# A change to a kernel

A Trainium2 kernel in raw Bass for eight cores. Each change is traced through the code before it is run; then its result is given, and at the end why.

## The inputs

From the reference program:

~~~python
kernel_name = 'mk_adj_resnorm_d1_adj_256_132656'
_drawn_inputs = setup_inputs
def setup_inputs(seed: int = 0):
    np.random.seed(seed)
    _w = jnp.asarray
    def _rec_inputs():
        import jax
        import jax.numpy as jnp
        _gk = jax.random.key(seed)
        x = -0.0005207 + 1.001 * jax.random.normal(jax.random.fold_in(_gk, 1), (8192, 256), jnp.float32)
        _w = (1.0 + jnp.arange(8192, dtype=jnp.float32)) ** -0.5
        _w = _w / _w.mean()
        _pij = jnp.clip(0.000488281 * _w[:, None] * _w[None, :], 0.0, 1.0)
        _a = jax.random.uniform(jax.random.fold_in(_gk, 2), (8192, 8192)) < _pij
        adj = _a.astype(jnp.int32)
        return x, adj
    x, adj = _rec_inputs()
    def _L0_gnn_setup():
        import jax, jax.numpy as jnp
        import numpy as np
        N, IN_DIM, OUT_DIM = (8192, 256, 256)
        NEG_INF = -1000000000.0
        key = jax.random.key(seed)
        k1, k2, k3, k4 = jax.random.split(key, 4)
        X = jax.random.normal(k1, (N, IN_DIM), dtype=jnp.float32)
        A = jax.random.randint(k2, (N, N), 0, 2).astype(jnp.int32)
        W_fc = jax.random.normal(k3, (IN_DIM, OUT_DIM), dtype=jnp.float32) * (1.0 / np.sqrt(IN_DIM))
        b_fc = jnp.zeros((OUT_DIM,), dtype=jnp.float32)
        w_att = jax.random.normal(k4, (2 * OUT_DIM,), dtype=jnp.float32) * (1.0 / np.sqrt(2 * OUT_DIM))
        b_att = jnp.zeros((), dtype=jnp.float32)
        return {'X': X, 'A': A, 'W_fc': W_fc, 'b_fc': b_fc, 'w_att': w_att, 'b_att': b_att}
    _L0_gnn_all = _L0_gnn_setup()
    _L0_gnn_in = {k: v for k, v in _L0_gnn_all.items() if k in ('W_fc', 'b_fc', 'w_att', 'b_att', )}
    del _L0_gnn_all
    return {
        "x": x,
        "adj": adj,
        "L0_gnn_W_fc": _L0_gnn_in["W_fc"],
        "L0_gnn_b_fc": _L0_gnn_in["b_fc"],
        "L0_gnn_w_att": _L0_gnn_in["w_att"],
        "L0_gnn_b_att": _L0_gnn_in["b_att"],
    }
def setup_inputs(seed=0):
    import zlib
    import numpy as np
    out = dict(_drawn_inputs(seed))
    spreads = {'L0_gnn_b_fc': (0.0, 0.1)}
    factors = {}
    for name, (base, spread) in spreads.items():
        noise = np.random.default_rng([zlib.crc32(name.encode()), seed]).standard_normal(out[name].shape)
        drawn = base * np.exp(spread * noise) if base else spread * noise
        out[name] = jnp.asarray(drawn.astype(out[name].dtype))
    for name, factor in factors.items():
        out[name] = (out[name] * factor).astype(out[name].dtype)
    return out
~~~

## The kernel

This version passes the check below.

~~~python
from contextlib import ExitStack, contextmanager
from math import e as EULER, log
import numpy as np
import concourse.bass as bass
from concourse import mybir
F32 = mybir.dt.float32
F16 = mybir.dt.float16
BF16 = mybir.dt.bfloat16
I32 = mybir.dt.int32
ALU = mybir.AluOpType
ACT = mybir.ActivationFunctionType
AX = mybir.AxisListType
CORES = 8
P = 128
N = 8192
D = 256
KD = D // P
ATT = 2 * KD
WT_COLS = tuple(ATT + k * (D + 1) for k in range(KD + 1))
E1 = D + 1
GS = E1 + 1
ROWS = N // CORES
HALVES = 2
IT = ROWS // HALVES // P
RT = HALVES * IT
HW = IT * P
JT = 4
NB = N // P // JT
NT = NB * JT
CW = JT * HW
XW = JT * D
SIDE = 384
SEG_BLOCKS = (1, 1, 2, 3, 3, 3, 3)
SEGS = len(SEG_BLOCKS)
SEG_START = tuple(sum(SEG_BLOCKS[:s]) for s in range(SEGS + 1))
LAST_BLOCKS = 3
TRANSPOSE_STEP, PROJECT_STEP = 1, 3
RAW, MSK, GR = 5, 6, 4
CHUNKS = [(b, h) for b in range(NB - LAST_BLOCKS) for h in range(HALVES)]
CHUNKS += [(b, h) for h in range(HALVES) for b in range(NB - LAST_BLOCKS, NB)]
NCH = len(CHUNKS)
AT = {c: n for n, c in enumerate(CHUNKS)}
OPENED = {AT[(b, 0)]: b for b in range(NB)}
PARTS = 2
WARM_UP, WARM_ON, WARM_LAST = 23, 24, 24
SOURCE_SLOT, BIAS_SLOT, SUM_SLOT, FOLD_SLOT, GUARD_SLOT = 6, 19, 9, 25, 27
ROW_LOADS_AFTER = 15
CONSTANTS = 12
EPS = 1e-5
NEG_INF = -1.0e9
SCALE = 2.0 ** 10
TINY = 2.0 ** -60
RANGE_MAX, SCORE_MAX, W_MAX, VAR_MAX = 8.0, 1024.0, 2.0, 1.0e30
G_MAX, G_MIN, G_SRC, G_W, G_CONST, G_RANGE, G_ROWS = range(7)
GUARDS = G_ROWS + RT
def segment_of(b):
    return max(s for s in range(SEGS) if SEG_START[s] <= b)
def score_slot(q):
    s = segment_of(q)
    first, slots = AT[(SEG_START[s - 1], 0)], 2 * SEG_BLOCKS[s - 1]
    return first + max(0, slots - 3 - (SEG_START[s + 1] - 1 - q))
def top_slot(s):
    return score_slot(SEG_START[s + 1] - 1)
SPREAD_AT = (None, 1, 3, 6, 12, 18, 24)
SPREAD_BANK = (0, 0, 1, 4, 5, 6, 7)
SPREADS = {n: s for s, n in enumerate(SPREAD_AT) if s}
TOTAL_PIECES = ((6, 0, SIDE - E1), (7, SIDE - E1, 2 * (SIDE - E1)), (5, 2 * (SIDE - E1), D))
SCORED_IN = {n: [q for q in range(1, NB) if score_slot(q) == n] for n in range(NCH)}
TOP_STARTS = {top_slot(s): s for s in range(1, SEGS)}
def build(nc, x_nodes, adjT, WT, W_b, out):
    with ExitStack() as ctx:
        def sb(name, shape, dt=F32):
            return ctx.enter_context(nc.sbuf_tensor(name, shape, dt))
        def sem(name):
            return ctx.enter_context(nc.semaphore(name))
        x_all = sb("x_all", [P, NT, D])
        G = sb("G", [P, GR * JT, 2, GS], F16)
        raw = sb("raw", [P, RAW, CW], I32)
        mask = sb("mask", [P, MSK, CW], F16)
        xb = sb("xb", [P, RT, D])
        y = sb("y", [P, RT, D])
        Zf = sb("Zf", [P, IT, E1 + 3])
        ZT = sb("ZT", [P, 2, D])
        row_consts = sb("row_consts", [P, KD * D + D + 1])
        att_WT = sb("att_WT", [P, ATT + KD * (D + 1)])
        wcol = sb("wcol", [P, 2 * KD, P])
        wd = sb("wd", [P, D + 1])
        ws = sb("ws", [P, D + 1])
        ones = sb("ones", [P, P])
        ident = sb("ident", [P, P])
        diag = sb("diag", [P, P])
        junk_dve = sb("junk_dve", [P, 2, D], BF16)
        junk_src = sb("junk_src", [P, 2, D], BF16)
        xsum = sb("xsum", [P, JT, D])
        prior = sb("prior", [P, E1])
        s_dst = sb("s_dst", [P, NT])
        s_src = sb("s_src", [P, RT])
        e = sb("e", [P, NT])
        top_part = sb("top_part", [P, SEGS])
        top = sb("top", [P, SEGS])
        shift = sb("shift", [P, 1])
        above = sb("above", [P, NT])
        euler = sb("euler", [P, JT])
        top_drop = sb("top_drop", [P, SEGS])
        rescale = sb("rescale", [P, SEGS])
        guard = sb("guard", [P, G_ROWS])
        limit = sb("limit", [P, G_ROWS])
        within = sb("within", [P, GUARDS])
        held = sb("held", [P, 1])
        wtop = sb("wtop", [P, 4])
        flag = sb("flag", [P, 1], I32)
        rden = sb("rden", [P, RT])
        stats = sb("stats", [P, RT, 6])
        mv = sb("mv", [P, RT, 2])
        var = sb("var", [P, RT])
        rstd = sb("rstd", [P, RT])
        shift_out = sb("shift_out", [P, RT])
        mhalf = sb("mhalf", [P, 1])
        warm = sb("warm", [P, 1])
        warm16 = sb("warm16", [P, P], F16)
        step_bias = sb("step_bias", [P, 1])
        banks = ctx.enter_context(nc.psum_tensor("banks", [P, 8, 512], F32))
        Wsb = row_consts[:, 0:KD * D].rearrange("p (k d) -> p k d", k=KD)
        bx, batt = row_consts[:, KD * D:KD * D + D], row_consts[:, KD * D + D:KD * D + D + 1]
        wt_in = [sem("wt_in0"), sem("wt_in1")]
        consts_in = sem("consts_in")
        raw0_in = [sem("raw0_in0"), sem("raw0_in1")]
        x_in = [sem(f"x_in{b}") for b in range(NB)]
        raw_in = [sem(f"raw_in{s}") for s in range(RAW)]
        warm_set, const_set, ident_set = sem("warm_set"), sem("const_set"), sem("ident_set")
        wcol_set, wvec_mm, wvec_set = sem("wcol_set"), sem("wvec_mm"), sem("wvec_set")
        score_set, src_set = sem("score_set"), sem("src_set")
        top_part_set, diag_set, top_mm, top_set = sem("top_part_set"), sem("diag_set"), sem("top_mm"), sem("top_set")
        shift_set, above_set, drop_set = sem("shift_set"), sem("above_set"), sem("drop_set")
        e_set, rescale_set = sem("e_set"), sem("rescale_set")
        den_hi_set, den_set, hi_set, g_set = sem("den_hi_set"), sem("den_set"), sem("hi_set"), sem("g_set")
        mask0_set, mask_set = sem("mask0_set"), sem("mask_set")
        mm_done, tile_done = sem("mm_done"), sem("tile_done")
        rescaled = [sem("rescaled0"), sem("rescaled1")]
        xsum_set, fold_set, prior_mm, prior_set = sem("xsum_set"), sem("fold_set"), sem("prior_mm"), sem("prior_set")
        xb_set, guard_set, checked = sem("xb_set"), sem("guard_set"), sem("checked")
        held_set, held_mm, flag_set, stored = sem("held_set"), sem("held_mm"), sem("flag_set"), sem("stored")
        class Finish:
            def __init__(self, path):
                self.zf_set, self.rden_set = sem(path + "_zf_set"), sem(path + "_rden_set")
                self.zt_mm, self.zt_set, self.y_mm = sem(path + "_zt_mm"), sem(path + "_zt_set"), sem(path + "_y_mm")
                self.y_set, self.stats_set, self.mv_set = sem(path + "_y_set"), sem(path + "_stats_set"), sem(path + "_mv_set")
                self.var_set, self.rstd_set, self.shift_set = sem(path + "_var_set"), sem(path + "_rstd_set"), sem(path + "_shift_set")
                self.out_dve, self.out_act = sem(path + "_out_dve"), sem(path + "_out_act")
        fast, slow = Finish("fast"), Finish("slow")
        gen_step, gen_raw_used = sem("gen_step"), sem("gen_raw_used")
        gen_raw_in = [sem("gen_raw_in0"), sem("gen_raw_in1")]
        gen_src_mm, gen_max, gen_diff, gen_p = sem("gen_src_mm"), sem("gen_max"), sem("gen_diff"), sem("gen_p")
        gen_mm, gen_diag_set, gen_top_set, gen_stored = sem("gen_mm"), sem("gen_diag_set"), sem("gen_top_set"), sem("gen_stored")
        def mask_made(n, part=PARTS - 1):
            return mask_set, (n - 1) * PARTS + part + 1
        def raw_there(n):
            return raw_in[n % RAW], 16 * (n // RAW + (n % RAW > 0))
        def mask_part(part):
            return slice(part * CW // PARTS, (part + 1) * CW // PARTS)
        def bank(r):
            return banks[:, r, :]
        def side(r):
            return banks[:, r, SIDE:SIDE + P]
        def g_slot(b):
            return G[:, b % GR * JT:(b % GR + 1) * JT, :, :]
        def block_done(b):
            return AT[(b, 1)] + 1
        gen_f32 = mask[:, :, :].rearrange("p s w -> p (s w)").bitcast(F32)
        gen_on, gen_score, gen_diffs = (gen_f32[:, k * CW:(k + 1) * CW] for k in range(3))
        gen_probs = raw[:, 2, :].bitcast(F32)
        gen_src = xsum[:, :, :].rearrange("p t d -> p (t d)")
        gen_rows = G[:, :, :, :].rearrange("p t k c -> p (t k c)").bitcast(F32)
        gen_top, gen_peak = gen_rows[:, 0:HW], gen_rows[:, HW:2 * HW]
        gen_diag = Zf[:, :, :].rearrange("p t c -> p (t c)")[:, 0:HW]
        def transpose_sums(pe, f, r):
            pe.wait_ge(f.zf_set, r + 1)
            for k in range(KD):
                last = nc.tensor.transpose(bank(r)[:, k * P:(k + 1) * P], Zf[:, r % IT, k * P:(k + 1) * P], ident[:, :])
            last.then_inc(f.zt_mm, 1)
        def transposed(act, f, r):
            act.wait_ge(f.zt_mm, r + 1)
            if r >= 2:
                act.wait_ge(f.y_mm, r - 1)
            nc.scalar.activation(ZT[:, r % 2, :], bank(r)[:, 0:D], ACT.Copy).then_inc(f.zt_set, 1)
        def y_bank(r):
            return bank(r)[:, D:2 * D]
        def project(pe, f, r):
            pe.wait_ge(f.zt_set, r + 1)
            for k in range(KD):
                last = nc.tensor.matmul(y_bank(r), ZT[:, r % 2, k * P:(k + 1) * P], Wsb[:, k, :], start=(k == 0), stop=(k == KD - 1))
            last.then_inc(f.y_mm, 1)
        def reciprocal(dve, f, r):
            dve.wait_ge(f.zf_set, r + 1)
            nc.vector.reciprocal(rden[:, r:r + 1], Zf[:, r % IT, D:E1]).then_inc(f.rden_set, 1)
        def residual(dve, f, r):
            dve.wait_ge(f.y_mm, r + 1)
            dve.wait_ge(f.rden_set, r + 1)
            nc.vector.scalar_tensor_tensor(out=y[:, r, :], in0=y_bank(r), scalar=rden[:, r:r + 1],
                                           in1=xb[:, r, :], op0=ALU.mult, op1=ALU.add).then_inc(f.y_set, 1)
        def moments(dve, f, r):
            dve.wait_ge(f.y_set, r + 1)
            nc.vector.bn_stats(stats[:, r, :], y[:, r, :]).then_inc(f.stats_set, 1)
        def deviation(dve, f, r):
            dve.wait_ge(f.stats_set, r + 1)
            nc.vector.bn_aggr(mv[:, r, :], stats[:, r, :]).then_inc(f.mv_set, 1)
        def end_of(dve, f, r):
            residual(dve, f, r)
            moments(dve, f, r)
            deviation(dve, f, r)
        def inverse_deviation(pool, f, r):
            pool.wait_ge(f.mv_set, r + 1)
            nc.gpsimd.tensor_scalar(var[:, r:r + 1], mv[:, r, 1:2], EPS, None, ALU.add).then_inc(f.var_set, 1)
            pool.wait_ge(f.var_set, r + 1)
            nc.gpsimd.tensor_tensor(rstd[:, r:r + 1], var[:, r:r + 1], mhalf[:, :], ALU.pow).then_inc(f.rstd_set, 1)
        def on_act(r):
            return IT <= r < RT - 1
        def mean_shift(pool, f, r):
            pool.wait_ge(f.rstd_set, r + 1)
            nc.gpsimd.tensor_scalar(shift_out[:, r:r + 1], mv[:, r, 0:1], rstd[:, r:r + 1], -1.0, ALU.mult, ALU.mult)\
              .then_inc(f.shift_set, 1)
        def normalise_act(act, f, r):
            act.wait_ge(f.shift_set, r - IT + 1)
            nc.scalar.activation(y[:, r, :], y[:, r, :], ACT.Identity, bias=shift_out[:, r:r + 1],
                                 scale=rstd[:, r:r + 1]).then_inc(f.out_act, 1)
        def normalise_dve(dve, f, r):
            dve.wait_ge(f.rstd_set, r + 1)
            nc.vector.tensor_scalar(y[:, r, :], y[:, r, :], mv[:, r, 0:1], rstd[:, r:r + 1],
                                    ALU.subtract, ALU.mult).then_inc(f.out_dve, 1)
        def store(sp, f, r0, r1, done):
            on_dve = sum(not on_act(r) for r in range(r1))
            if any(not on_act(r) for r in range(r0, r1)):
                sp.wait_ge(f.out_dve, on_dve)
            if r1 > on_dve and any(on_act(r) for r in range(r0, r1)):
                sp.wait_ge(f.out_act, r1 - on_dve)
            sp.dma_start(out[:, r0 * D:r1 * D], y[:, r0:r1, :].rearrange("p r d -> p (r d)")).then_inc(done, 16)
        block = ctx.enter_context(nc.Block())
        @contextmanager
        def general_path(engine, ahead, name):
            again = engine.value_load(flag[0:1, 0:1], min_val=0, max_val=1)
            engine.br_cond(again == 0, name, block.end_bb).branch_hint(ahead)
            with nc.body(name, valid_engines=[engine.engine]):
                yield
                engine.br(block.end_bb)
        @block.sync
        def _(sp):
            ahead = sp.mark_branch_hint_location()
            def load_nodes(q):
                sp.dma_start(x_all[:, q * JT:(q + 1) * JT, :], x_nodes[q].rearrange("p (t d) -> p t d", t=JT))\
                  .then_inc(x_in[q], 16)
            for k, (c0, c1) in enumerate(((0, WT_COLS[1]), (WT_COLS[1], WT_COLS[2]))):
                sp.dma_start(att_WT[:, c0:c1], WT[:, c0:c1]).then_inc(wt_in[k], 16)
            for n, (b, h) in enumerate(CHUNKS):
                if n:
                    for q in SCORED_IN[n]:
                        load_nodes(q)
                if n == RAW:
                    sp.wait_ge(mask0_set, JT)
                elif n > RAW:
                    sp.wait_ge(*mask_made(n - RAW))
                if n == 0:
                    for part in range(2):
                        at = slice(part * CW // 2, (part + 1) * CW // 2)
                        sp.dma_start(raw[:, 0, at], adjT[b, h, :, at]).then_inc(raw0_in[part], 16)
                    for q in SCORED_IN[0]:
                        load_nodes(q)
                else:
                    sp.dma_start(raw[:, n % RAW, :], adjT[b, h]).then_inc(raw_in[n % RAW], 16)
                if n == ROW_LOADS_AFTER:
                    sp.dma_start(row_consts[:, :], W_b).then_inc(consts_in, 16)
            store(sp, fast, 0, IT, stored)
            store(sp, fast, IT, RT - 2, stored)
            store(sp, fast, RT - 2, RT - 1, stored)
            store(sp, fast, RT - 1, RT, stored)
            sp.wait_ge(flag_set, 1)
            sp.wait_ge(stored, 16 * 4)
            with general_path(sp, ahead, "general_sp"):
                for h in range(HALVES):
                    for step in range(2 * NB):
                        n = 2 * NB * h + step
                        if n >= 2:
                            sp.wait_ge(gen_raw_used, n - 1)
                        sp.dma_start(raw[:, n % 2, :], adjT[step % NB, h]).then_inc(gen_raw_in[n % 2], 16)
                store(sp, slow, 0, RT, gen_stored)
                sp.wait_ge(gen_stored, 16)
        @block.gpsimd
        def _(pool):
            ahead = pool.mark_branch_hint_location()
            nc.gpsimd.memset(ones[:, :], 1.0).then_inc(const_set, 1)
            nc.gpsimd.memset(ident[:, :], 0.0).then_inc(const_set, 1)
            pool.wait_ge(const_set, 2)
            nc.gpsimd.affine_select(out=ident[:, :], in_=ident[:, :], compare_op=ALU.not_equal, fill=1.0,
                                    base=0, pattern=[[-1, P]], channel_multiplier=1).then_inc(ident_set, 1)
            nc.gpsimd.memset(step_bias[:, :], -100.0).then_inc(const_set, 1)
            nc.gpsimd.memset(euler[:, :], EULER).then_inc(const_set, 1)
            nc.gpsimd.memset(mhalf[:, :], -0.5).then_inc(const_set, 1)
            nc.gpsimd.memset(prior[:, D:E1], N * TINY).then_inc(const_set, 1)
            for column, bound in ((G_MAX, SCORE_MAX), (G_MIN, SCORE_MAX), (G_SRC, SCORE_MAX),
                                  (G_W, W_MAX), (G_CONST, SCORE_MAX), (G_RANGE, RANGE_MAX)):
                nc.gpsimd.memset(limit[:, column:column + 1], bound).then_inc(const_set, 1)
            pool.wait_ge(const_set, CONSTANTS)
            for s in range(1, SEGS):
                pool.wait_ge(drop_set, s)
                nc.gpsimd.tensor_tensor(rescale[:, s:s + 1], euler[:, 0:1], top_drop[:, s:s + 1], ALU.pow)\
                  .then_inc(rescale_set, 1)
                pool.wait_ge(above_set, s)
                for b in range(SEG_START[s], SEG_START[s + 1]):
                    of_block = slice(b * JT, (b + 1) * JT)
                    nc.gpsimd.tensor_tensor(e[:, of_block], euler[:, :], above[:, of_block], ALU.pow).then_inc(e_set, 1)
            for r in range(RT):
                inverse_deviation(pool, fast, r)
                if on_act(r):
                    mean_shift(pool, fast, r)
            pool.wait_ge(flag_set, 1)
            with general_path(pool, ahead, "general_pool"):
                for h in range(HALVES):
                    pool.wait_ge(gen_top_set, h + 1)
                    nc.gpsimd.partition_all_reduce(gen_peak, gen_top, P, bass.bass_isa.ReduceOp.max).then_inc(gen_max, 1)
                    for r in range(h * IT, (h + 1) * IT):
                        inverse_deviation(pool, slow, r)
                        if on_act(r):
                            mean_shift(pool, slow, r)
        @block.scalar
        def _(act):
            ahead = act.mark_branch_hint_location()
            def exponentials():
                act.wait_ge(shift_set, 1)
                nc.scalar.activation(e[:, 0:JT], s_dst[:, 0:JT], ACT.Exp, bias=shift[:, 0:1]).then_inc(e_set, 1)
            def high(b):
                act.wait_ge(x_in[b], 16)
                act.wait_ge(e_set, b + 1)
                if b >= GR:
                    act.wait_ge(mm_done, block_done(b - GR))
                for t in range(JT):
                    j = b * JT + t
                    nc.scalar.activation(g_slot(b)[:, t, 0, 0:D], x_all[:, j, :], ACT.Copy, scale=e[:, j:j + 1])\
                      .then_inc(hi_set, 1)
            def rescale_high(s):
                act.wait_ge(rescale_set, s)
                act.wait_ge(mm_done, block_done(SEG_START[s] - 1))
                for r in range(IT, RT):
                    nc.scalar.activation(bank(r)[:, 0:E1], bank(r)[:, 0:E1], ACT.Copy, scale=rescale[:, s:s + 1])\
                      .then_inc(rescaled[1], 1)
            def to_mask(n):
                act.wait_ge(*raw_there(n))
                if n >= MSK:
                    act.wait_ge(mm_done, n - MSK + 1)
                for part in range(PARTS):
                    at = mask_part(part)
                    nc.scalar.activation(mask[:, n % MSK, at], raw[:, n % RAW, at], ACT.Sigmoid, bias=step_bias[:, 0:1],
                                         scale=200.0).then_inc(mask_set, 1)
            act.dma_start(x_all[:, 0:JT, :], x_nodes[0].rearrange("p (t d) -> p t d", t=JT)).then_inc(x_in[0], 16)
            act.wait_ge(const_set, CONSTANTS)
            nc.scalar.activation(warm[:, :], step_bias[:, :], ACT.Exp)
            exponentials()
            high(0)
            for n, (b, h) in enumerate(CHUNKS):
                if n:
                    to_mask(n)
                if n in OPENED and b and b in SEG_START:
                    rescale_high(segment_of(b))
                if n + 1 in OPENED:
                    high(OPENED[n + 1])
                if n == NCH - 2:
                    for r in range(2):
                        transposed(act, fast, r)
            for r in range(2, RT):
                transposed(act, fast, r)
            for r in range(IT, RT - 1):
                normalise_act(act, fast, r)
            act.wait_ge(flag_set, 1)
            with general_path(act, ahead, "general_act"):
                for n in range(HALVES * NB):
                    act.wait_ge(gen_diff, n + 1)
                    if n:
                        act.wait_ge(gen_mm, n)
                    nc.scalar.activation(gen_probs, gen_diffs, ACT.Exp).then_inc(gen_p, 1)
                    if n % NB == NB - 1:
                        rows = range(n // NB * IT, (n // NB + 1) * IT)
                        for r in rows:
                            transposed(act, slow, r)
                        for r in rows:
                            if on_act(r):
                                normalise_act(act, slow, r)
        @block.vector
        def _(dve):
            ahead = dve.mark_branch_hint_location()
            def scores(q):
                dve.wait_ge(x_in[q], 16)
                if q:
                    dve.wait_ge(wvec_set, 1)
                    vector = wd[:, 0:D]
                else:
                    dve.wait_ge(wvec_mm, 1)
                    vector = bank(6)[:, 0:D]
                for t in range(q * JT, (q + 1) * JT):
                    if t >= 2:
                        dve.wait_ge(score_set, t - 1)
                    nc.vector.tensor_tensor_reduce(out=junk_dve[:, t % 2, :], in0=x_all[:, t, :], in1=vector, scale=1.0,
                                                   scalar=0.0, op0=ALU.mult, op1=ALU.add,
                                                   accum_out=s_dst[:, t:t + 1]).then_inc(score_set, 1)
            def start_top(s):
                dve.wait_ge(score_set, SEG_START[s + 1] * JT)
                nc.vector.tensor_reduce(top_part[:, s:s + 1], s_dst[:, 0:SEG_START[s + 1] * JT], AX.X, ALU.max).then_inc(top_part_set, 1)
                dve.wait_ge(top_part_set, s + 1)
                if s:
                    dve.wait_ge(top_mm, s)
                else:
                    dve.wait_ge(ident_set, 1)
                nc.vector.tensor_scalar(diag[:, :], ident[:, :], top_part[:, s:s + 1], None, ALU.mult).then_inc(diag_set, 1)
            def finish_top(s):
                dve.wait_ge(top_mm, s + 1)
                nc.vector.tensor_reduce(top[:, s:s + 1], side(SPREAD_BANK[s]), AX.X, ALU.max).then_inc(top_set, 1)
                dve.wait_ge(top_set, s + 1)
                if s == 0:
                    nc.vector.tensor_scalar(shift[:, 0:1], top[:, 0:1], -1.0, log(SCALE), ALU.mult, ALU.add).then_inc(shift_set, 1)
                    return
                tiles = slice(SEG_START[s] * JT, SEG_START[s + 1] * JT)
                nc.vector.tensor_tensor(top_drop[:, s:s + 1], top[:, s - 1:s], top[:, s:s + 1], ALU.subtract).then_inc(drop_set, 1)
                nc.vector.tensor_scalar(above[:, tiles], s_dst[:, tiles], top[:, s:s + 1], log(SCALE), ALU.subtract, ALU.add)\
                  .then_inc(above_set, 1)
            def low(b):
                g, tiles = g_slot(b), slice(b * JT, (b + 1) * JT)
                dve.wait_ge(e_set, b + 1)
                if b >= GR:
                    dve.wait_ge(mm_done, block_done(b - GR))
                nc.vector.tensor_copy(g[:, :, 0, D], e[:, tiles]).then_inc(den_hi_set, 1)
                dve.wait_ge(den_hi_set, b + 1)
                nc.vector.tensor_tensor(g[:, :, 1, D], e[:, tiles], g[:, :, 0, D], ALU.subtract).then_inc(den_set, 1)
                for t in range(JT):
                    j = b * JT + t
                    dve.wait_ge(hi_set, j + 1)
                    nc.vector.scalar_tensor_tensor(out=g[:, t, 1, 0:D], in0=x_all[:, j, :], scalar=e[:, j:j + 1],
                                                   in1=g[:, t, 0, 0:D], op0=ALU.mult, op1=ALU.subtract).then_inc(g_set, 1)
            def rescale_low(s):
                dve.wait_ge(rescale_set, s)
                dve.wait_ge(mm_done, AT[(SEG_START[s] - 1, 0)] + 1)
                for r in range(IT):
                    nc.vector.tensor_scalar(bank(r)[:, 0:E1], bank(r)[:, 0:E1], rescale[:, s:s + 1], None, ALU.mult)\
                      .then_inc(rescaled[0], 1)
            def source_score(r):
                if r == 0:
                    dve.wait_ge(wvec_set, 2)
                if r >= 2:
                    dve.wait_ge(src_set, r - 1)
                nc.vector.tensor_tensor_reduce(out=junk_src[:, r % 2, :], in0=x_all[:, r, :], in1=ws[:, 0:D], scale=1.0,
                                               scalar=0.0, op0=ALU.mult, op1=ALU.add,
                                               accum_out=s_src[:, r:r + 1]).then_inc(src_set, 1)
            def add_block(q):
                if q == 1:
                    first = x_all[:, 0:JT, :]
                else:
                    dve.wait_ge(xsum_set, q - 1)
                    first = xsum[:, :, :]
                nc.vector.tensor_tensor(xsum[:, :, :], first, x_all[:, q * JT:(q + 1) * JT, :], ALU.add).then_inc(xsum_set, 1)
            def fold():
                dve.wait_ge(xsum_set, NB - 1)
                nc.vector.tensor_tensor(xsum[:, 0:2, :], xsum[:, 0:2, :], xsum[:, 2:4, :], ALU.add).then_inc(xsum_set, 1)
                dve.wait_ge(xsum_set, NB)
                nc.vector.tensor_tensor(xsum[:, 0, :], xsum[:, 0, :], xsum[:, 1, :], ALU.add).then_inc(fold_set, 1)
            def keep_prior():
                dve.wait_ge(prior_mm, 1)
                for r, c0, c1 in TOTAL_PIECES:
                    nc.vector.tensor_scalar(prior[:, c0:c1], bank(r)[:, E1:E1 + c1 - c0], TINY, None, ALU.mult).then_inc(prior_set, 1)
            def guard_parts():
                dve.wait_ge(top_set, SEGS)
                nc.vector.tensor_copy(guard[:, G_MAX:G_MAX + 1], top[:, SEGS - 1:SEGS]).then_inc(guard_set, 1)
                nc.vector.tensor_reduce(guard[:, G_MIN:G_MIN + 1], s_dst[:, :], AX.X, ALU.min, negate=True).then_inc(guard_set, 1)
                dve.wait_ge(src_set, RT)
                nc.vector.tensor_reduce(guard[:, G_SRC:G_SRC + 1], s_src[:, :], AX.X, ALU.max,
                                        apply_absolute_value=True).then_inc(guard_set, 1)
                dve.wait_ge(consts_in, 16)
                nc.vector.tensor_reduce(guard[:, G_W:G_W + 1], row_consts[:, 0:KD * D], AX.X,
                                        ALU.max, apply_absolute_value=True).then_inc(guard_set, 1)
                for c, value in enumerate((wd[:, D:D + 1], ws[:, D:D + 1], batt)):
                    nc.vector.tensor_copy(wtop[:, c:c + 1], value).then_inc(checked, 1)
                dve.wait_ge(checked, 3)
                nc.vector.tensor_reduce(guard[:, G_CONST:G_CONST + 1], wtop[:, 0:3], AX.X, ALU.max,
                                        apply_absolute_value=True).then_inc(guard_set, 1)
                dve.wait_ge(guard_set, 5)
                nc.vector.tensor_tensor(guard[:, G_RANGE:G_RANGE + 1], guard[:, G_MAX:G_MAX + 1], guard[:, G_MIN:G_MIN + 1],
                                        ALU.add).then_inc(guard_set, 1)
                dve.wait_ge(guard_set, 6)
                nc.vector.tensor_tensor(within[:, 0:G_ROWS], guard[:, 0:G_ROWS], limit[:, 0:G_ROWS], ALU.is_le).then_inc(checked, 1)
            def rows_held():
                dve.wait_ge(fast.mv_set, RT)
                nc.vector.tensor_scalar(within[:, G_ROWS:GUARDS], mv[:, :, 1], VAR_MAX, None, ALU.is_le).then_inc(checked, 1)
                dve.wait_ge(checked, 5)
                nc.vector.tensor_reduce(held[:, :], within[:, :], AX.X, ALU.min).then_inc(held_set, 1)
            def raise_flag():
                dve.wait_ge(held_mm, 1)
                nc.vector.tensor_scalar(flag[:, :], bank(0)[:, 0:1], P - 0.5, None, ALU.is_ge).then_inc(flag_set, 1)
            def sums(r):
                dve.wait_ge(tile_done, r + 1)
                if r >= IT:
                    dve.wait_ge(fast.zt_mm, r - IT + 1)
                    dve.wait_ge(fast.rden_set, r - IT + 1)
                nc.vector.tensor_tensor(Zf[:, r % IT, 0:E1], prior[:, :], bank(r)[:, 0:E1], ALU.add).then_inc(fast.zf_set, 1)
            nc.vector.memset(warm16[:, :], 0.0).then_inc(warm_set, 1)
            dve.wait_ge(const_set, 1)
            dve.wait_ge(wt_in[0], 16)
            for c in range(ATT):
                nc.vector.tensor_scalar(wcol[:, c, :], ones[:, :], att_WT[:, c:c + 1], None, ALU.mult).then_inc(wcol_set, 1)
            scores(0)
            start_top(0)
            finish_top(0)
            for t in range(JT):
                dve.wait_ge(raw0_in[t // 2], 16)
                at = slice(t * HW, (t + 1) * HW)
                nc.vector.tensor_scalar(mask[:, 0, at], raw[:, 0, at], 0, None, ALU.is_gt).then_inc(mask0_set, 1)
            low(0)
            nc.vector.tensor_copy(wd[:, :], bank(6)[:, 0:D + 1]).then_inc(wvec_set, 1)
            dve.wait_ge(wvec_mm, 2)
            nc.vector.tensor_copy(ws[:, :], bank(7)[:, 0:D + 1]).then_inc(wvec_set, 1)
            for n, (b, h) in enumerate(CHUNKS):
                if n in SPREADS:
                    finish_top(SPREADS[n])
                if n + 1 in OPENED:
                    after = OPENED[n + 1]
                    if after in SEG_START:
                        rescale_low(segment_of(after))
                    low(after)
                for q in SCORED_IN[n]:
                    scores(q)
                if n in TOP_STARTS:
                    start_top(TOP_STARTS[n])
                if 0 <= n - SOURCE_SLOT < RT:
                    source_score(n - SOURCE_SLOT)
                if n == BIAS_SLOT:
                    dve.wait_ge(consts_in, 16)
                if 0 <= n - BIAS_SLOT < RT:
                    r = n - BIAS_SLOT
                    nc.vector.tensor_tensor(xb[:, r, :], x_all[:, r, :], bx, ALU.add).then_inc(xb_set, 1)
                if 1 <= n - SUM_SLOT < NB:
                    add_block(n - SUM_SLOT)
                if n == GUARD_SLOT:
                    guard_parts()
                if n == FOLD_SLOT:
                    fold()
                if n == FOLD_SLOT + 2:
                    keep_prior()
            dve.wait_ge(prior_set, len(TOTAL_PIECES))
            dve.wait_ge(const_set, CONSTANTS)
            for r in range(IT):
                sums(r)
                reciprocal(dve, fast, r)
            dve.wait_ge(xb_set, RT)
            for r in range(IT):
                end_of(dve, fast, r)
                if r:
                    normalise_dve(dve, fast, r - 1)
            for r in range(IT, RT):
                sums(r)
                reciprocal(dve, fast, r)
                if r == IT:
                    normalise_dve(dve, fast, IT - 1)
                if r >= IT + 2:
                    end_of(dve, fast, r - 2)
            end_of(dve, fast, RT - 2)
            end_of(dve, fast, RT - 1)
            rows_held()
            normalise_dve(dve, fast, RT - 1)
            raise_flag()
            dve.wait_ge(flag_set, 1)
            with general_path(dve, ahead, "general_dve"):
                done = [0]
                def step(instruction):
                    done[0] += 1
                    instruction.then_inc(gen_step, 1)
                    dve.wait_ge(gen_step, done[0])
                def tile(ap, t):
                    return ap[:, t * HW:(t + 1) * HW]
                step(nc.vector.tensor_scalar(s_src[:, :], s_src[:, :], ws[:, D:D + 1], None, ALU.add))
                step(nc.vector.tensor_scalar(s_dst[:, :], s_dst[:, :], wd[:, D:D + 1], None, ALU.add))
                for h in range(HALVES):
                    if h:
                        dve.wait_ge(slow.zt_mm, IT)
                        dve.wait_ge(slow.rden_set, IT)
                    for t in range(IT):
                        step(nc.vector.tensor_scalar(gen_diag[:, t * P:(t + 1) * P], ident[:, :],
                                                     s_src[:, h * IT + t:h * IT + t + 1], None, ALU.mult))
                    dve.sem_inc(gen_diag_set, 1)
                    dve.wait_ge(gen_src_mm, h + 1)
                    step(nc.vector.tensor_copy(gen_src[:, 0:HW], bank(7)))
                    for s in range(2 * NB):
                        b, n = s % NB, 2 * NB * h + s
                        dve.wait_ge(gen_raw_in[n % 2], 16 * (n // 2 + 1))
                        step(nc.vector.tensor_scalar(gen_on, raw[:, n % 2, :], 0.0, None, ALU.is_gt))
                        dve.sem_inc(gen_raw_used, 1)
                        for t in range(JT):
                            step(nc.vector.tensor_scalar(tile(gen_score, t), gen_src[:, 0:HW],
                                                         s_dst[:, b * JT + t:b * JT + t + 1], batt, ALU.add, ALU.add))
                        step(nc.vector.tensor_tensor(gen_score, gen_score, gen_on, ALU.mult))
                        step(nc.vector.tensor_scalar(gen_on, gen_on, 1.0, -NEG_INF, ALU.subtract, ALU.mult))
                        if s > NB:
                            dve.wait_ge(gen_p, NB * h + b)
                        step(nc.vector.tensor_tensor(gen_diffs, gen_score, gen_on, ALU.add))
                        if s == NB:
                            dve.sem_inc(gen_top_set, 1)
                            dve.wait_ge(gen_max, h + 1)
                        for t in range(JT):
                            if s == 0 and t == 0:
                                step(nc.vector.tensor_copy(gen_top, tile(gen_diffs, t)))
                            elif s < NB:
                                step(nc.vector.tensor_tensor(gen_top, gen_top, tile(gen_diffs, t), ALU.max))
                            else:
                                step(nc.vector.tensor_tensor(tile(gen_diffs, t), tile(gen_diffs, t), gen_peak, ALU.subtract))
                        if s >= NB:
                            dve.sem_inc(gen_diff, 1)
                    dve.wait_ge(gen_mm, NB * (h + 1))
                    for r in range(h * IT, (h + 1) * IT):
                        step(nc.vector.tensor_copy(Zf[:, r % IT, 0:D], bank(r % IT)[:, 0:D]))
                        nc.vector.tensor_copy(Zf[:, r % IT, D:E1], bank(IT + r % IT)[:, 0:1]).then_inc(slow.zf_set, 1)
                        reciprocal(dve, slow, r)
                    for r in range(h * IT, (h + 1) * IT):
                        end_of(dve, slow, r)
                        if not on_act(r):
                            normalise_dve(dve, slow, r)
        @block.tensor
        def _(pe):
            ahead = pe.mark_branch_hint_location()
            def warm_up(count):
                for _ in range(count):
                    nc.tensor.matmul(bank(5)[:, 0:P], warm16[:, :], warm16[:, :], start=True, stop=True)
            def broadcast_top(s):
                pe.wait_ge(diag_set, s + 1)
                nc.tensor.matmul(side(SPREAD_BANK[s]), ones[:, :], diag[:, :], start=(s == 0), stop=True, skip_group_check=True).then_inc(top_mm, 1)
            def total_nodes():
                pe.wait_ge(fold_set, 1)
                pe.wait_ge(rescaled[1], IT * (SEGS - 1))
                for r, c0, c1 in TOTAL_PIECES:
                    last = nc.tensor.matmul(bank(r)[:, E1:E1 + c1 - c0], ones[:, :], xsum[:, 0, c0:c1], start=False, stop=True, skip_group_check=True)
                last.then_inc(prior_mm, 1)
            def product(n, t, i, part):
                b, h = CHUNKS[n]
                at = t * HW + i * P
                return nc.tensor.matmul(bank(h * IT + i)[:, 0:E1], mask[:, n % MSK, at:at + P], g_slot(b)[:, t, part, 0:E1],
                                        start=(b == 0 and t == 0 and part == 0),
                                        stop=(b + 1 in SEG_START and t == JT - 1 and part == 1), skip_group_check=True)
            def first_products():
                for t in range(JT):
                    pe.wait_ge(mask0_set, t + 1)
                    for part, (column_set, part_set) in enumerate(((den_hi_set, hi_set), (den_set, g_set))):
                        pe.wait_ge(column_set, 1)
                        pe.wait_ge(part_set, t + 1)
                        for i in range(IT):
                            last = product(0, t, i, part)
                last.then_inc(mm_done, 1)
            def products(n):
                b, h = CHUNKS[n]
                s = segment_of(b)
                opens, last_block = b == SEG_START[s], b == NB - 1
                if n == 1:
                    pe.wait_ge(wvec_set, 2)
                if n - 1 in SPREADS:
                    pe.wait_ge(top_set, SPREADS[n - 1] + 1)
                if n == AT[(NB - LAST_BLOCKS, HALVES - 1)]:
                    pe.wait_ge(prior_set, len(TOTAL_PIECES))
                if h == 0:
                    pe.wait_ge(den_set, b + 1)
                pairs = [(t, i) for t in range(JT) for i in range(IT)]
                if last_block:
                    half = JT // 2
                    pairs = [(t, i) for t in range(half) for i in range(IT)] + [(t, i) for i in range(IT) for t in range(half, JT)]
                for t, i in pairs:
                    if h == 0 and (i == 0 or last_block):
                        pe.wait_ge(g_set, b * JT + t + 1)
                    if i == 0 and t % (JT // PARTS) == 0:
                        pe.wait_ge(*mask_made(n, t * PARTS // JT))
                    if opens and s and t == 0:
                        pe.wait_ge(rescaled[h], IT * (s - 1) + i + 1)
                    for part in range(2):
                        last = product(n, t, i, part)
                    if last_block and t == JT - 1:
                        last.then_inc(tile_done, 1)
                        if h == HALVES - 1:
                            between_tiles(i)
                    if n >= NCH - LAST_BLOCKS and i == IT - 1 and not last_block:
                        between_chunks(JT * (n - (NCH - LAST_BLOCKS)) + t)
                if not last_block:
                    last.then_inc(mm_done, 1)
            def between_chunks(step):
                if step == 0:
                    pe.wait_ge(consts_in, 16)
                if 0 <= step - PROJECT_STEP < IT:
                    project(pe, fast, step - PROJECT_STEP)
                if 0 <= step - TRANSPOSE_STEP < IT:
                    transpose_sums(pe, fast, step - TRANSPOSE_STEP)
            def between_tiles(i):
                if i >= 1:
                    transpose_sums(pe, fast, IT + i - 1)
                if i >= 2:
                    project(pe, fast, IT + i - 2)
            pe.wait_ge(warm_set, 1)
            warm_up(WARM_UP)
            for k in range(2 * KD):
                pe.wait_ge(wcol_set, k + 1)
                pe.wait_ge(wt_in[k % KD], 16)
                last = nc.tensor.matmul(bank(6 + k // KD)[:, 0:D + 1], wcol[:, k, :],
                                        att_WT[:, WT_COLS[k % KD]:WT_COLS[k % KD + 1]], start=(k % KD == 0), stop=(k % KD == KD - 1))
                if k % KD == KD - 1:
                    last.then_inc(wvec_mm, 1)
            warm_up(WARM_ON)
            broadcast_top(0)
            warm_up(WARM_LAST)
            pe.wait_ge(top_set, 1)
            first_products()
            for n in range(1, NCH):
                if n in SPREADS:
                    broadcast_top(SPREADS[n])
                if n == FOLD_SLOT + 2:
                    total_nodes()
                products(n)
            transpose_sums(pe, fast, RT - 1)
            for r in range(RT - 2, RT):
                project(pe, fast, r)
            pe.wait_ge(held_set, 1)
            nc.tensor.matmul(bank(0)[:, 0:1], ones[:, :], held[:, :], start=True, stop=True).then_inc(held_mm, 1)
            pe.wait_ge(flag_set, 1)
            with general_path(pe, ahead, "general_pe"):
                for h in range(HALVES):
                    pe.wait_ge(gen_diag_set, h + 1)
                    if h:
                        pe.wait_ge(slow.y_set, IT)
                    nc.tensor.matmul(bank(7), ones[:, :], gen_diag, start=True, stop=True).then_inc(gen_src_mm, 1)
                    for b in range(NB):
                        n = NB * h + b
                        pe.wait_ge(gen_p, n + 1)
                        for t in range(JT):
                            for i in range(IT):
                                at = t * HW + i * P
                                lhs = gen_probs[:, at:at + P]
                                nc.tensor.matmul(bank(i)[:, 0:D], lhs, x_all[:, b * JT + t, :],
                                                 start=(b == 0 and t == 0), stop=(b == NB - 1 and t == JT - 1))
                                last = nc.tensor.matmul(bank(IT + i)[:, 0:1], lhs, ones[:, 0:1],
                                                        start=(b == 0 and t == 0), stop=(b == NB - 1 and t == JT - 1))
                        last.then_inc(gen_mm, 1)
                    for r in range(h * IT, (h + 1) * IT):
                        transpose_sums(pe, slow, r)
                        if r % IT:
                            project(pe, slow, r - 1)
                    project(pe, slow, (h + 1) * IT - 1)
def kernel(**inputs):
    import concourse.bacc as bacc
    from concourse.bass_utils import run_bass_kernel_spmd
    x = np.ascontiguousarray(inputs["x"])
    adj = np.asarray(inputs["adj"])
    W = np.ascontiguousarray(inputs["L0_gnn_W_fc"])
    b_fc = np.asarray(inputs["L0_gnn_b_fc"])
    w_att = np.asarray(inputs["L0_gnn_w_att"])
    WT = np.concatenate([W.T.reshape(KD, P, D), b_fc.reshape(KD, P, 1)], axis=2)
    att = w_att.reshape(2, KD, P)[::-1].reshape(ATT, P).T
    shared = {
        "WT": np.ascontiguousarray(np.concatenate([att, WT.transpose(1, 0, 2).reshape(P, KD * (D + 1))], axis=1)),
        "W_b": np.ascontiguousarray(np.concatenate(
            [W.reshape(KD, P, D).transpose(1, 0, 2).reshape(P, KD * D), np.repeat(b_fc.reshape(1, D), P, axis=0),
             np.repeat(np.asarray(inputs["L0_gnn_b_att"]).reshape(1, 1), P, axis=0)], axis=1)),
    }
    per_core = []
    for c in range(CORES):
        rows = slice(c * ROWS, (c + 1) * ROWS)
        nodes = np.roll(x, -c * ROWS, axis=0).reshape(NB, JT, P, D)
        edges = np.roll(adj[rows], -c * ROWS, axis=1).reshape(HALVES, HW, NB, JT, P)
        own = {
            "x_nodes": np.ascontiguousarray(nodes.transpose(0, 2, 1, 3)).reshape(NB, P, XW),
            "adjT": np.ascontiguousarray(edges.transpose(2, 0, 4, 3, 1)).reshape(NB, HALVES, P, CW),
        }
        per_core.append({**shared, **own})
    nc = bacc.Bacc("TRN2", target_bir_lowering=False, num_devices=1)
    names = ["x_nodes", "adjT", "WT", "W_b"]
    args = [nc.dram_tensor(f"in_{k}", per_core[0][k].shape, mybir.dt.from_np(per_core[0][k].dtype),
                           kind="ExternalInput").ap() for k in names]
    out = nc.dram_tensor("out", (P, RT * D), F32, kind="ExternalOutput").ap()
    build(nc, *args, out)
    r = run_bass_kernel_spmd(nc, [{f"in_{k}": m[k] for k in names} for m in per_core], core_ids=list(range(CORES)))
    return np.concatenate([r.results[c]["out"].reshape(P, RT, D).transpose(1, 0, 2).reshape(ROWS, D)
                           for c in range(CORES)])
~~~

## The check

Each version is built for the chip and then run in the instruction-level simulator with its race detector on. The run must end, and the outputs must be finite and agree with the reference within bounds. A version can fail by a data race, a semaphore race, a deadlock, NaN or inf, wrong values, a read of memory that it has not written, or a refusal by the build. The simulator fills memory that was never written with NaN and refuses most reads of bytes that still belong to an earlier tile. The race detector takes semaphore waits and drains, with what follows from them, as order. Queue order serves between TensorE's matmuls and transposes, except in the row-tile case below; on another engine it does not order a compute instruction's write after an earlier compute instruction's read, whatever the distance. It also counts as data races, when nothing orders them, two engines on one PSUM bank and 32-partition quadrant, reads included; two matmuls from different row tiles of one tiling mode into one bank and quadrant; and two Pool instructions in which different Q7 cores both read or both write the same 16 partitions, the cores being counted from each operand's start partition. A wait on an engine's compute instruction covers its earlier compute instructions. Most reads of SBUF or PSUM bytes last written under another tensor's name are refused, padding included.

## Change 1, to the kernel above

~~~diff
--- before.py
+++ after.py
@@ -30,7 +30,7 @@
 CW = JT * HW
 XW = JT * D
 SIDE = 384
-SEG_BLOCKS = (1, 1, 2, 3, 3, 3, 3)
+SEG_BLOCKS = (1, 1, 2, 2, 2, 2, 3, 3)
 SEGS = len(SEG_BLOCKS)
 SEG_START = tuple(sum(SEG_BLOCKS[:s]) for s in range(SEGS + 1))
 LAST_BLOCKS = 3
@@ -61,8 +61,8 @@
     return first + max(0, slots - 3 - (SEG_START[s + 1] - 1 - q))
 def top_slot(s):
     return score_slot(SEG_START[s + 1] - 1)
-SPREAD_AT = (None, 1, 3, 6, 12, 18, 24)
-SPREAD_BANK = (0, 0, 1, 4, 5, 6, 7)
+SPREAD_AT = (None, 1, 3, 6, 10, 14, 18, 23)
+SPREAD_BANK = (0, 0, 1, 4, 5, 6, 7, 2)
 SPREADS = {n: s for s, n in enumerate(SPREAD_AT) if s}
 TOTAL_PIECES = ((6, 0, SIDE - E1), (7, SIDE - E1, 2 * (SIDE - E1)), (5, 2 * (SIDE - E1), D))
 SCORED_IN = {n: [q for q in range(1, NB) if score_slot(q) == n] for n in range(NCH)}
~~~

### Trace

1. Hunks in order.
   - Hunk 1: `SEG_BLOCKS` becomes (1,1,2,2,2,2,3,3). `SEGS` goes from 7 to 8, which resizes `top_part`, `top`, `top_drop` and `rescale`. `SEG_START`, `score_slot`, `top_slot`, `SCORED_IN` and `TOP_STARTS` follow.
   - Hunk 2: `SPREAD_AT` gives the broadcast slots 1, 3, 6, 10, 14, 18, 23 for segments 1 to 7. `SPREAD_BANK` adds bank 2 for segment 7. `SPREADS` follows.

2. Segment arithmetic. The sum is 1+1+2+2+2+2+3+3 = 16, and NB = 8192/128/4 = 16. `SEG_START` = (0,1,2,4,6,8,10,13,16). Block 13 still opens a segment, matching `LAST_BLOCKS = 3`. `AT[(b,0)]` is 2b for b below 13, then 26, 27, 28; h = 1 of the last three is 29 to 31. The grown tiles add 4 bytes each.

3. Score slots from `first + max(0, slots - 3 - (SEG_START[s + 1] - 1 - q))`.
   - q=1: slot 0. q=2,3: slot 2.
   - q=4,5: first 4, slots 4, giving 4 and 5. q=6,7: 8 and 9. q=8,9: 12 and 13.
   - q=10,11,12: first 16, slots 4, giving 16, 16, 17.
   - q=13,14,15: first AT[(10,0)] = 20, slots 6, giving 21, 22, 23.
   
   So `top_slot` for s = 1..7 is 0, 2, 5, 9, 13, 17, 23.

4. Does each broadcast slot come after its top slot? Pairs (top, spread): (0,1), (2,3), (5,6), (9,10), (13,14), (17,18), (23,23). The first six have spread = top + 1. The seventh has both in slot 23, so the order inside one trip of the vector loop decides.

5. Vector queue, trip n = 23. The body begins `if n in SPREADS: finish_top(SPREADS[n])`, that is `finish_top(7)`, whose first line is `dve.wait_ge(top_mm, s + 1)`: top_mm >= 8. Only later in the same trip come `for q in SCORED_IN[n]: scores(q)` for q = 15, and `if n in TOP_STARTS: start_top(TOP_STARTS[n])`, which is `start_top(7)`.

6. Can top_mm reach 8 otherwise? It is incremented only by `broadcast_top`, once per segment, so the eighth increment is `broadcast_top(7)`. That begins `pe.wait_ge(diag_set, s + 1)`: diag_set >= 8. `diag_set` is incremented only in `start_top`, once per segment; trips before 23 have run start_top(0) to start_top(6), leaving 7. The eighth sits behind the vector queue's blocked wait. Vector waits for TensorE, and TensorE waits for Vector. No other engine increments either semaphore, so the cycle stays closed.

7. Does anything fail before slot 23? Ordinary spread, s = 4: `start_top(4)` at n = 9 brings diag_set to 5; PE at n = 10 broadcasts into bank 5, columns 384 to 511; chunk 10 has h = 0 and writes banks 0 to 3 while Vector reads bank 5. Chunk 11 first waits `top_set` >= 5. s = 5 and 6 at chunks 14 and 18 (h = 0) use banks 6 and 7 likewise. Those banks are disjoint from the concurrent products.

8. Could ScalarE's `rescale_high` meet those bank reads? It opens with `act.wait_ge(rescale_set, s)`, and rescale_set follows `drop_set`, issued after `top_set`. For s = 4 it runs at chunk 12 after mm_done 12. The earlier one (s = 3, chunk 8) is finished before products(9) passes `rescaled[1]` >= 12, ahead of the chunk 10 broadcast. Ordered.

9. Do the rescales still find their finished tops? `rescale_low` runs one trip before opening: s = 3 at n = 7, s = 4 at 11, s = 5 at 15, s = 6 at 19, against finish_top at 6, 10, 14 and 18. Each wait is met by an earlier trip, and Pool's powers need only `drop_set` and `above_set`.

10. Are x blocks there for `add_block(q)`? It runs at n = q + 9, for instance q = 13 at n = 22, after `scores(13)` at 21 waited `x_in[13]`. Covered through the trips reached.

11. Bank 2 for segment 7 at chunk 23 (h = 1, banks 4 to 7) would be disjoint from the products, and the start-false write would find its bits clear there after the first product's `start`. The bank choice is sound but is never reached.

12. Weighing: the wait cycle at slot 23 is met on every schedule, with no race found ahead of it. The forecast is a deadlock: `finish_top(7)` precedes the `start_top(7)` that feeds it.

Verdict before the run: it deadlocks (chance of passing: 2 in 100).

### Result

The version deadlocked.

~~~text
DeadlockException: Deadlock detected!
simulate(): machine quiescent with 55 timeline(s) still parked — deadlock:
  core 0 I-130: parked on SemWait { wait: SyncWait { sync_type: semaphore, id: 148, ant_name: Some("mask_set"), wait_mode: sem_ge_imm, wait_value: Some(52), wait_reg: None }, receive_overhead_ns: 0 }
  core 0 I-1342: parked on SemWait { wait: SyncWait { sync_type: semaphore, id: 136, ant_name: Some("top_mm"), wait_mode: sem_ge_imm, wait_value: Some(8), wait_reg: None }, receive_overhead_ns: 7 }
  core 0 I-333: parked on SemWait { wait: SyncWait { sync_type: semaphore, id: 140, ant_name: Some("drop_set"), wait_mode: sem_ge_imm, wait_value: Some(7), wait_reg: None }, receive_overhead_ns: 35 }
[cut]
~~~

## Trying a fix

Steps 4 to 6 found this: I-1342's `top_mm` >= 8 is `finish_top(7)`, ahead of `start_top(7)` in trip 23; I-333's `drop_set` >= 7 is Pool behind it. I-130's `mask_set` 52 is likely the load of chunk 31. The output is cut. Slot 25 keeps bank 2 off the h = 0 products; 24 would not.

~~~diff
--- before.py
+++ after.py
@@ -62,5 +62,5 @@
 def top_slot(s):
     return score_slot(SEG_START[s + 1] - 1)
-SPREAD_AT = (None, 1, 3, 6, 10, 14, 18, 23)
+SPREAD_AT = (None, 1, 3, 6, 10, 14, 18, 25)
 SPREAD_BANK = (0, 0, 1, 4, 5, 6, 7, 2)
 SPREADS = {n: s for s, n in enumerate(SPREAD_AT) if s}
~~~

Trip 23 now runs `start_top(7)`, and trip 25 finishes it before its own `rescale_low(7)` and `low(13)`, as slots 1 and 3 already do. Chunk 25 writes banks 4 to 7, chunk 26 waits `top_set` >= 8, and bank 2's side columns hold clear bits, so the start-false write overwrites. The remaining risk is a hidden ordering fault in late slots; the waits on `rescaled[1]` (28) and `top_set` (8) both follow `SEGS`, so passing is likely. Chance of passing: 92 in 100.

The patched version passed the check.

The pass confirms that `start_top(7)` in trip 23 now precedes `finish_top(7)` in trip 25, and that bank 2 serves beside chunk 25; the patched version was not run on a chip. The patch cures the fault and keeps the new segments. It gives up the trips between segment 7's top and its first use: `rescale_low(7)` and `low(13)` now follow in the same trip. The other six pairs need no mending.

## Why change 1 failed

The rule that decides the case is that a queue runs its instructions in order, so a wait must not depend on an increment behind it in the same queue. In the first kernel the last pair was `top_slot(6)` = 23 against spread 24, a trip apart. A chip would hang too: the waits in the code form the cycle, and the Trainium skill lists an unsatisfiable set of semaphore waits as a cause of hangs.

The trace in hindsight. Steps 4 to 6 decided it, and they hold: the equal pair of slots, the order inside the trip, and no other source for the missing counts. One wording in step 6 is loose: `start_top(0)` runs before the loop, not in a trip, but the count of 7 for `diag_set` stands. Step 11's view of bank 2 was not reached in the first run; the patched version uses that bank at slot 25, again beside an h = 1 chunk, and the check accepted it there.

To carry over. When segments or slots of a software pipeline are re-cut, recompute for each segment the trip that produces and the trip that consumes; if the consuming trip comes first, the queue blocks on itself; if they coincide, the order of statements inside the loop body decides whether it does.
